# A change to a kernel

A Trainium2 kernel in raw Bass. Each change is traced through the code before it is run; then its result is given, and at the end why.

## The inputs

From the reference program:

~~~python
kernel_name = 'mk_audio_tower_d1_tok_audfeat768_r4_43c7cb'
~~~

The reference program's inputs, by name, type and shape:

~~~text
x: float32 [64, 256, 192]
L0_tok_gamma: float32 [192]
L0_tok_beta: float32 [192]
L0_tok_w: float32 [192]
L0_tok_b: float32 [1]
L0_attn_w_key: float32 [512, 192]
L0_attn_w_value: float32 [512, 192]
L0_attn_w_query: float32 [512, 192]
L0_attn_w_gate: float32 [8, 192]
L0_attn_w_out: float32 [192, 512]
L0_ffn_gate_w: float32 [192, 16]
L0_ffn_gate_b: float32 [16]
L0_ffn_bias: float32 [16]
L0_ffn_Wu: float32 [16, 192, 128]
L0_ffn_bu: float32 [16, 128]
L0_ffn_Wg: float32 [16, 192, 128]
L0_ffn_bg: float32 [16, 128]
L0_ffn_Wd: float32 [16, 128, 192]
L0_ffn_bd: float32 [16, 192]
L0_ffn_sWu: float32 [192, 128]
L0_ffn_sbu: float32 [128]
L0_ffn_sWg: float32 [192, 128]
L0_ffn_sbg: float32 [128]
L0_ffn_sWd: float32 [128, 192]
L0_ffn_sbd: float32 [192]
~~~

## The kernel

This version passes the check below. Parts that the changes do not touch are left out, as marked.

~~~python
from contextlib import ExitStack
import concourse.bass as bass
from concourse import mybir
B, N, D = 64, 256, 192
KEEP = int(N * 0.7)
STEPS = KEEP + KEEP % 2
TILES = STEPS // 2
TPC = 5
CHUNKS = TILES // TPC
CS = 2 * TPC
NH, DK = 8, 64
E, G, HID = 16, 8, 128
TOP = 4
SCALE = 2.5
EPS = 1e-5
DECAY, WRITE = 0.95, 0.1
HD = D // 2
R = CS * NH
CT = TPC * 128
HT = CT // 2
ROUNDS = (STEPS + 7) // 8
XC = 8
XCHUNKS = 128 // XC
XBUF = 3
S0 = STEPS // 2
TOK = TILES * 128
BLK = 256
BT2 = BLK // 128
ROOM = TOK + BLK
BLOCKS = (TOK * TOP - E) // BLK + E
BLOCKS += -BLOCKS % 4
ROWLEN = D + 2 * E
SKIP = 1.0e7
AHEAD = 4
WAW = 2 * 2 * HID
def tower(nc, a, out):
    f32, u32, i32, bf16 = mybir.dt.float32, mybir.dt.uint32, mybir.dt.int32, mybir.dt.bfloat16
    ALU, ACT, AX = mybir.AluOpType, mybir.ActivationFunctionType, mybir.AxisListType
    es = ExitStack()
    with es:
        sb = lambda name, shape, dt=f32: es.enter_context(nc.sbuf_tensor(name, shape, dt))
        pb = lambda name, p, n: es.enter_context(nc.psum_tensor(name, [p, n], f32))
        sem = lambda name: es.enter_context(nc.semaphore(name))
# ... lines 44 to 71 left out
        AT = kv[0:HD, 0:2 * STEPS * NH].rearrange("p (c n) -> p c n", c=2)
        BT = kv[0:HD, 2 * STEPS * NH:4 * STEPS * NH].rearrange("p (c n) -> p c n", c=2)
        W = sb("W", [HD, 2, D])
        taken = [0]
        def in_kv(p, n):
            lo = taken[0]
            taken[0] += n
            assert taken[0] <= 4 * STEPS * NH
            return kv[0:p, lo:lo + n]
# ... lines 81 to 102 left out
        gidx = sb("gidx", [128, TILES + 2 * TPC], u32)
# ... lines 104 to 106 left out
        def in_h(p, x, y):
            lo = spare[0]
            spare[0] += x * y
            assert spare[0] <= TILES * D - 128 * 6
            return h[0:p, lo:lo + x * y].rearrange("p (x y) -> p x y", x=x)
# ... lines 112 to 123 left out
        gcur = [sb(f"gcur{u}", [128, TPC], u32) for u in range(2)]
        hin = [sb(f"hin{u}", [128, TPC, D]) for u in range(2)]
        rows = [sb(f"rows{u}", [128, TPC, ROWLEN]) for u in range(2)]
        slots = [sb(f"slots{u}", [128, TPC, TOP], u32) for u in range(2)]
# ... lines 128 to 133 left out
        P = sb("P", [R, CT])
# ... lines 135 to 151 left out
        picked = sb("picked", [128, (TPC + 1) * E], bf16)
# ... lines 153 to 180 left out
        YW = TPC * TOP * D
        yin = [wall[:, u * YW:(u + 1) * YW].rearrange("p (j n) -> p j n", j=TPC) for u in range(2)]
        fin = hin
        X = [pb("X0", 128, 512), pb("X1", 128, 512)]
        O = [pb("O0", 128, 512), pb("O1", 128, 512)]
        U = [pb("U0", 128, 512), pb("U1", 128, 512)]
        V = [pb("V0", 128, 512), pb("V1", 128, 512)]
        score_d = nc.dram_tensor("score_d", [128, 128], f32, kind="Internal").ap()
        lists = nc.dram_tensor("lists", [E * ROOM + BLK, ROWLEN], f32, kind="Internal").ap()
        yk = nc.dram_tensor("yk", [TOK * TOP, D], f32, kind="Internal").ap()
        row0_d = nc.dram_tensor("row0_d", [1, STEPS], u32, kind="Internal").ap()
# ... lines 192 to 206 left out
        def reach(name, m, k=None):
            per = {**per_chunk, **per_block}[name]
            return per * (m + AHEAD) + (per if k is None else k)
        def wait(eng, name, m, k=None):
            eng.wait_ge(s[name], reach(name, m, k))
        def wait_reg(eng, name, m, k=None):
            wait_alone(eng, s[name], reach(name, m, k))
        def wait_alone(eng, what, count):
            register = eng.to_reg(count)
            eng.wait_ge(s["weights"], NLOAD)
            eng.wait_ge(what, register)
        def pipeline(eng, first, second, third):
            def ahead(i, r, d):
                return i + (r + d) // 4, (r + d) % 4
            def step(i, r, last=4):
                if r + 2 < last:
                    first(*ahead(i, r, 2))
                if r + 1 < last:
                    second(*ahead(i, r, 1))
                if third:
                    third(i, r)
            first(0, 0)
            first(0, 1)
            second(0, 0)
            with eng.Fori(0, BLOCKS // 4 - 1) as i:
                for r in range(4):
                    step(i, r, last=8)
            for r in range(4):
                step(BLOCKS // 4 - 1, r)
        def _bc(ap, pos, n):
            shape = list(ap.shape)
            u = ap.unsqueeze(pos)
            shape.insert(pos, n)
            return u.to_broadcast(shape)
        loads = []
        SCAT = 16 * TPC * TOP
        CREDIT = SCAT // 2
        YSC = 16 * BT2
# ... lines 245 to 247 left out
            def load(dst, src):
                sp.dma_start(dst, src).then_inc(s["weights"], 16)
                loads.append(1)
            def xload(i):
                sp.dma_start(xin[:, i % XBUF, :], a["x"].rearrange("b (u n) d -> (b u) (n d)", u=2)
                             [:, i * XC * D:(i + 1) * XC * D]).then_inc(s[f"x_loaded{i % XBUF}"], 16)
# ... lines 254 to 329 left out
            def load_y(c, u):
                sp.dma_start(yin[u], yrows[bass.ds(c * (TPC * 128), TPC * 128), :].rearrange("(j p) n -> p j n", p=128))\
                    .then_inc(s[f"yl{u}"], 16)
# ... lines 333 to 354 left out
        NLOAD = 16 * len(loads)
        @block.gpsimd
        def _(pool):
            for name, per in {**per_chunk, **per_block}.items():
                pool.sem_inc(s[name], AHEAD * per)
            pool.wait_ge(s["weights"], NLOAD)
            pool.wait_ge(s["var_ready"], 1)
            nc.gpsimd.tensor_tensor(xrs[:, :], xvar[:, :], mhalf[:, :], ALU.pow).then_inc(s["rstd_ready"], 1)
            xrows = a["x"].rearrange("b n d -> (b n) d")
            pool.wait_ge(s["kone_ready"], 1)
            for i in range(2):
                pool.indirect_dma_start(out=x0[:, i, :], out_offset=None, in_=xrows,
                                        in_offset=bass.IndirectOffsetOnAxis(ap=kone[:, i, :], axis=0)).then_inc(s["x0_in"], 16)
            pool.wait_ge(s["x0_mv"], 1)
            nc.gpsimd.tensor_scalar(x0r[:, :], x0mv[:, :, 1], EPS, None, ALU.add).then_inc(s["x0_rstd0"], 1)
            pool.wait_ge(s["x0_rstd0"], 1)
            nc.gpsimd.tensor_tensor(x0r[:, :], x0r[:, :], mhalf[0:S0, 0:2], ALU.pow).then_inc(s["x0_rstd"], 1)
            def gather(u):
                for j in range(TPC):
                    pool.indirect_dma_start(out=hin[u][:, j, :], out_offset=None, in_=xrows,
                                            in_offset=bass.IndirectOffsetOnAxis(ap=gcur[u][:, j:j + 1], axis=0)).then_inc(s[f"gath{u}"], 16)
            pool.wait_ge(s["pad_ready"], 2)
            for u in range(2):
                pool.dma_start(lists[E * ROOM + 128 * u:E * ROOM + 128 * u + 128, :], pad[:, u, :]).then_inc(s[f"scat{u}"], CREDIT)
            for u in range(2):
                pool.wait_ge(s["gcur_done"], AHEAD + 1 + u)
                gather(u)
            with pool.Fori(0, CHUNKS // 2) as i:
                for u in range(2):
                    c = 2 * i + u
                    wait_reg(pool, "h1_done", c)
                    wait_reg(pool, "gcur_done", c + 2)
                    gather(u)
                    wait_reg(pool, "rowx_done", c)
                    wait_reg(pool, "slots_done", c)
                    for k in range(TOP):
                        for j in range(TPC):
                            pool.indirect_dma_start(out=lists, out_offset=bass.IndirectOffsetOnAxis(ap=slots[u][:, j, k:k + 1], axis=0),
                                                    in_=rows[u][:, j, :], in_offset=None).then_inc(s[f"scat{u}"], 16)
            pool.wait_ge(s["table"], 1)
            for u in range(2):
                pool.wait_ge(s[f"scat{u}"], SCAT * (CHUNKS // 2) + CREDIT)
            for e in range(4):
                end = pool.value_load(carryi[0:1, e:e + 1], min_val=0, max_val=E * ROOM)
                pool.dma_start(lists[bass.ds(end, BLK), :].rearrange("(t p) d -> p t d", p=128), pad[:, :, :]).then_inc(s[f"ysc{e}"], YSC)
            with pool.Fori(0, BLOCKS // 4) as i:
                for r in range(4):
                    wait_reg(pool, "b_y", 4 * i + r)
                    for t in range(BT2):
                        pool.indirect_dma_start(out=yk, out_offset=bass.IndirectOffsetOnAxis(ap=dcur[r][:, t:t + 1], axis=0),
                                                in_=yb[r][:, t, :], in_offset=None, bounds_check=TOK * TOP - 1,
                                                oob_is_err=False).then_inc(s[f"ysc{r}"], 16)
            for u in range(2):
                pool.wait_ge(s[f"gath{u}"], 16 * TPC * (CHUNKS // 2 + 1))
            with pool.Fori(1, CHUNKS // 2 + 1) as it:
                for u in range(2):
                    wait_alone(pool, s[f"yl{u}"], 16 * it)
                    y4 = yin[u].rearrange("p j (k d) -> p j k d", k=TOP)
                    nc.gpsimd.tensor_tensor(y4[:, :, 2, :], y4[:, :, 2, :], y4[:, :, 3, :], ALU.add).then_inc(s[f"half_done{u}"], 1)
        @block.vector
        def _(dve):
# ... lines 416 to 422 left out
            v.memset(W[:, :, :], 0.0).then_inc(s["fills"], 1)
            v.memset(picked[:, :], 0.0).then_inc(s["fills"], 1)
            v.memset(wT[:, :], 1.0).then_inc(s["fills"], 1)
            v.memset(ones[:, :], 1.0).then_inc(s["fills"], 1)
# ... lines 427 to 489 left out
            v.tensor_copy(kone[:, :, 0], kidx[:, :]).then_inc(s["kone_ready"], 1)
# ... lines 491 to 511 left out
            def norm(hc, n, c):
                for j in range(TPC):
                    last = v.bn_stats(st[:, j, :], hc[:, j, :])
                last.then_inc(s["st_" + n], 1)
                wait_reg(dve, "st_" + n, c)
                for j in range(TPC):
                    last = v.bn_aggr(mv[:, j, :], st[:, j, :])
                last.then_inc(s["mv_" + n], 1)
                wait(dve, "sd_" + n, c)
                v.reciprocal(rs[:, :], sd[:, :]).then_inc(s["rs_" + n], 1)
                wait(dve, "rs_" + n, c)
                wait(dve, "tp_" + n, c - 1)
                if n == "b":
                    wait(dve, "rowx_done", c - 1)
                for j in range(TPC):
                    last = v.tensor_scalar(xn[n][:, j, :], hc[:, j, :], mv[:, j, 0:1], rs[:, j:j + 1], ALU.subtract, ALU.mult)
                last.then_inc(s["xn_" + n], 1)
            def resident(c):
                return h[:, bass.ds(c * (TPC * D), TPC * D)].rearrange("p (j d) -> p j d", d=D)
            def enter(i, u):
                c = 2 * i + u
                wait_alone(dve, s[f"gath{u}"], 16 * TPC * (i + 1))
                norm(hin[u], "a", c)
                wait(dve, "xn_a", c)
                v.tensor_tensor(hin[u][:, :, :], hin[u][:, :, :], xn["a"][:, :, :], ALU.add).then_inc(s["hx_done"], 1)
            def mask(c):
                for k in range(2):
                    wait(dve, "s_mm", c, k + 1)
                    wait(dve, "w_mm", c - 1)
                    dst = P[:, k * HT:(k + 1) * HT].rearrange("p (t b) -> p t b", b=64)
                    v.tensor_tensor(dst, U[k][0:R, 0:HT].rearrange("p (t b) -> p t b", b=64),
                                    _bc(causal[:, k * TPC:(k + 1) * TPC], 2, 64), ALU.mult).then_inc(s["P_done"], 1)
            def attend(i, u):
                c = 2 * i + u
                wait(dve, "hx_done", c)
                hc = resident(c)
                for j in range(TPC):
                    wait(dve, "o_mm", c, j + 1)
                    v.scalar_tensor_tensor(out=hc[:, j, :], in0=O[j % 2][:, 0:D], scalar=tdecay[:, j:j + 1], in1=hin[u][:, j, :],
                                           op0=ALU.mult, op1=ALU.add).then_inc(s["h1_done"], 1)
            def leave(c):
                wait(dve, "h1_done", c)
                wait(dve, "w_mm", c)
                wait(dve, "W_done", c - 1)
                Wf = W[:, :, :].rearrange("p c d -> p (c d)")
                v.scalar_tensor_tensor(out=Wf, in0=Wf, scalar=DECAY ** CS, in1=O[1][0:HD, 0:2 * D],
                                       op0=ALU.mult, op1=ALU.add).then_inc(s["W_done"], 1)
                norm(resident(c), "b", c)
            def route(i, u, mid):
                c = 2 * i + u
                wait(dve, "lg_mm", c)
                v.tensor_tensor(lg[:, :, :], O[0][:, 0:TPC * E].rearrange("p (j e) -> p j e", e=E), _bc(gb[:, :], 1, TPC), ALU.add)\
                    .then_inc(s["lg_done"], 1)
                wait(dve, "lg_done", c)
                v.tensor_reduce(mx[:, :], lg[:, :, :], AX.X, ALU.max).then_inc(s["mx_done"], 1)
                wait(dve, "mx_done", c)
# ... lines 568 to 613 left out
                last.then_inc(s["ehit_done"], 1)
                wait(dve, "ehit_done", c)
                wait(dve, "pos_mm", c - 1)
                pk = picked[:, 0:TPC * E].rearrange("p (j e) -> p j e", e=E)
                v.tensor_reduce(pk, hit4, AX.X, ALU.max).then_inc(s["picked_done"], 1)
                mid()
                wait(dve, "picked_done", c)
                dve.wait_ge(s[f"scat{u}"], SCAT * i + CREDIT)
                v.scalar_tensor_tensor(out=rows[u][:, :, D:D + E], in0=pk, scalar=SCALE,
                                       in1=prob[:, :, :], op0=ALU.mult, op1=ALU.mult).then_inc(s["wf_done"], 1)
                flat = prod[:, :, :].rearrange("p j (e k) -> p (j e) k", k=TOP)
                hflat = hit[:, :, :].rearrange("p j (e k) -> p (j e) k", k=TOP)
                wait(dve, "slots_done", c - 1)
                v.tensor_tensor(flat, hflat, _bc(rank[:, :], 1, TPC * E), ALU.mult).then_inc(s["rk_prod"], 1)
                wait(dve, "rk_prod", c)
# ... lines 629 to 642 left out
                with nc.allow_low_precision(reason="row numbers: whole, below 2 ** 24"):
                    v.tensor_reduce(slots[u][:, :, :], prod[:, :, :].rearrange("p j (e k) -> p j k e", k=TOP), AX.X, ALU.add)\
                        .then_inc(s["slots_done"], 1)
            def shared_product(c):
                for k in range(2):
                    wait(dve, "su_done", c, k + 1)
                    v.scalar_tensor_tensor(out=ac[:, k, :], in0=V[k][:, 0:HT], scalar=bg[:, E:E + 1], in1=su[:, k, :],
                                           op0=ALU.add, op1=ALU.mult).then_inc(s["ac_done"], 1)
            def shared_out(c):
                hc = resident(c)
                for j in range(TPC):
                    wait(dve, "y_mm", c, j + 1)
                    v.tensor_tensor(hc[:, j, :], O[j % 2][:, 0:D], hc[:, j, :], ALU.add).then_inc(s["h_done"], 1)
            def both(i, u):
                after = (i + 1, 0) if u else (i, 1)
                enter(*after)
                route(i, u, lambda: mask(2 * after[0] + after[1]))
                shared_product(2 * i + u)
                attend(*after)
                shared_out(2 * i + u)
                leave(2 * after[0] + after[1])
            dve.wait_ge(s["fills"], 9)
            enter(0, 0)
            mask(0)
            attend(0, 0)
            leave(0)
            with dve.Fori(0, CHUNKS // 2 - 1) as i:
                both(i, 0)
                both(i, 1)
            both(CHUNKS // 2 - 1, 0)
            route(CHUNKS // 2 - 1, 1, lambda: None)
            shared_product(CHUNKS - 1)
            shared_out(CHUNKS - 1)
            dve.wait_ge(s["carry_done"], CHUNKS + AHEAD)
            step = [0]
            def after(ins):
                step[0] += 1
                ins.then_inc(s["tail_mult"], 1)
                dve.wait_ge(s["tail_mult"], step[0])
# ... lines 682 to 698 left out
            def prepare(i, r):
                b = 4 * i + r
                e = dve.value_load(tabei[0:1, bass.ds(b, 1)], min_val=0, max_val=E - 1)
                wait(dve, "b_up", b - 2)
                v.tensor_copy(wac[r % 2][:, :], wa[:, bass.ds(e * WAW, WAW)]).then_inc(s["b_wa"], 1)
                dve.wait_ge(s[f"xl{r}"], 16 * (i + 1))
                dve.wait_ge(s[f"ysc{r}"], YSC * (i + 1))
                v.tensor_copy(dcur[r][:, :], xb[r][:, :, bass.ds(D + E + e, 1)].rearrange("p t o -> p (t o)"))
                v.tensor_copy(wcur[r][:, :], xb[r][:, :, bass.ds(D + e, 1)].rearrange("p t o -> p (t o)"))
                v.tensor_copy(bcur[r][:, 0:1], bu[:, bass.ds(e, 1)])
                v.tensor_copy(bcur[r][:, 1:2], bg[:, bass.ds(e, 1)]).then_inc(s["b_cur"], 1)
            def product(i, r):
                b = 4 * i + r
                wait(dve, "b_su", b)
                wait(dve, "b_cur", b)
                wait(dve, "b_down", b - 2)
                v.scalar_tensor_tensor(out=acb[r % 2][:, :], in0=U[r % 2][:, BLK:2 * BLK], scalar=bcur[r][:, 1:2],
                                       in1=sub[r % 2][:, :], op0=ALU.add, op1=ALU.mult).then_inc(s["b_ac"], 1)
            def scaled(i, r):
                wait(dve, "b_down", 4 * i + r)
                for t in range(BT2):
                    last = v.tensor_scalar(yb[r][:, t, :], O[r % 2][:, t * D:(t + 1) * D], wcur[r][:, t:t + 1], None, ALU.mult)
                last.then_inc(s["b_y"], 1)
            pipeline(dve, prepare, product, scaled)
            def finish(c, u, it, first):
                if not first:
                    dve.wait_ge(s[f"st{u}"], 32 * it - 32)
                dve.wait_ge(s[f"yl{u}"], 16 * it)
                y4 = yin[u].rearrange("p j (k d) -> p j k d", k=TOP)
                v.tensor_tensor(fin[u][:, :, :], y4[:, :, 0, :], y4[:, :, 1, :], ALU.add).then_inc(s[f"pair_done{u}"], 1)
                dve.wait_ge(s[f"pair_done{u}"], 2 * it - 1)
                v.tensor_tensor(fin[u][:, :, :], fin[u][:, :, :], h[:, bass.ds(c * (TPC * D), TPC * D)].rearrange("p (j d) -> p j d", d=D),
                                ALU.add).then_inc(s[f"pair_done{u}"], 1)
                dve.wait_ge(s[f"pair_done{u}"], 2 * it)
                dve.wait_ge(s[f"half_done{u}"], it)
                v.tensor_tensor(fin[u][:, :, :], fin[u][:, :, :], y4[:, :, 2, :], ALU.add).then_inc(s[f"fin_done{u}"], 1)
            for u in range(2):
                dve.wait_ge(s[f"gath{u}"], 16 * TPC * (CHUNKS // 2 + 1))
            for u in range(2):
                finish(u, u, 1, True)
            with dve.Fori(2, CHUNKS // 2 + 1) as it:
# ... lines 740 to 742 left out
        def _(act):
# ... lines 744 to 751 left out
            for c in range(2):
                last = ac_.activation(wgtb[:, c, :, :], _bc(wgt[:, c, :], 2, HD), ACT.Copy)
            last.then_inc(s["wgtb_ready"], 1)
            for i in range(2):
                act.wait_ge(s["x0_tp"], i + 1)
                ac_.activation(x0T[:, :, i:STEPS:2], X[i][0:HD, 0:256].rearrange("p (c t) -> p c t", c=2)[:, :, 0:S0], ACT.Copy)\
                    .then_inc(s["x0_copied"], 1)
            for hh in range(NH):
                act.wait_ge(s["gate_mm"], hh + 1)
                if hh:
                    act.wait_ge(s["bt_scaled"], 3 * hh)
                ac_.activation(gate[:, :], O[0][0:HD, 0:STEPS], ACT.Sigmoid).then_inc(s["gate_ready"], 1)
                for c in range(2):
                    act.wait_ge(s["at_mm"], 4 * hh + c + 1)
                    dst = AT[:, c, :].rearrange("p (s k) -> p s k", k=NH)[:, :, hh]
                    ac_.activation(dst, U[c][0:HD, 0:STEPS], ACT.Copy).then_inc(s["at_copied"], 1)
            act.wait_ge(s["bt_scaled"], 3 * NH)
            act.wait_ge(s["at_copied"], 2 * NH)
            act.wait_ge(s["odd_moved"], 16)
            act.wait_ge(s["kone_ready"], 1)
            for u in range(2):
                ac_.activation(gcur[u][:, :], gidx[:, u * TPC:(u + 1) * TPC], ACT.Copy).then_inc(s["gcur_done"], 1)
            def spread(n, c):
                wait(act, "mv_" + n, c)
                ac_.activation(sd[:, :], mv[:, :, 1], ACT.Sqrt, bias=epsc[:, :]).then_inc(s["sd_" + n], 1)
            def evac_T(n, c):
                for j in range(TPC):
                    wait(act, "tp_" + n, c, j + 1)
                    ac_.activation(xnT[n][:, :, j * 128:(j + 1) * 128], X[j % 2][0:HD, 0:256].rearrange("p (c t) -> p c t", c=2),
                                   ACT.Copy).then_inc(s["xT_" + n], 1)
            def keys_in(i, u):
                c = 2 * i + u
                wait(act, "ab_tp", c - 1)
                wait(act, "s_mm", c - 1)
                ac_.activation(ATc[:, :, :], AT[:, :, bass.ds(c * R, R)], ACT.Copy)
                ac_.activation(BTc[:, :, :], BT[:, :, bass.ds(c * R, R)], ACT.Copy).then_inc(s["abT_done"], 1)
                act.wait_ge(s[f"gath{u}"], 16 * TPC * (i + 1))
                ac_.activation(gcur[u][:, :], gidx[:, bass.ds((c + 2) * TPC, TPC)], ACT.Copy).then_inc(s["gcur_done"], 1)
            def keys_out(c):
                wait(act, "ab_tp", c)
                wait(act, "w_mm", c - 1)
                ac_.activation(Ac[:, :], O[0][0:R, 0:D], ACT.Copy, scale=DECAY ** CS)
                ac_.activation(Bc[:, :], O[0][0:R, D:2 * D], ACT.Copy).then_inc(s["ab_done"], 1)
            def experts_in(i, u):
                c = 2 * i + u
                wait(act, "up_mm", c - 1)
                evac_T("b", c)
                act.wait_ge(s[f"scat{u}"], SCAT * i + CREDIT)
                ac_.activation(rows[u][:, :, 0:D], xn["b"][:, :, :], ACT.Copy).then_inc(s["rowx_done"], 1)
                wait(act, "sub_done", c)
                ac_.activation(ex[:, :, :], lg[:, :, :], ACT.Exp).then_inc(s["ex_done"], 1)
                for k in range(2):
                    wait(act, "up_mm", c, k + 1)
                    wait(act, "ac_done", c - 1)
                    ac_.activation(su[:, k, :], U[k][:, 0:HT], ACT.Silu, bias=bu[:, E:E + 1]).then_inc(s["su_done"], 1)
            def weights_out(c):
                wait(act, "wT_tp", c)
                wait(act, "y_mm", c - 1)
                ac_.activation(wT[0:E, 0:384], X[0][0:E, 0:384], ACT.Copy)
                ac_.activation(wT[0:E, 384:CT], X[1][0:E, 0:CT - 384], ACT.Copy).then_inc(s["wT_done"], 1)
            def both(i, u):
                after = (i + 1, 0) if u else (i, 1)
                c, n = 2 * i + u, 2 * after[0] + after[1]
                keys_in(*after)
                spread("a", n)
                experts_in(i, u)
                keys_out(n)
                wait(act, "o_mm", n - 1)
                evac_T("a", n)
                weights_out(c)
                spread("b", n)
            keys_in(0, 0)
            keys_out(0)
            spread("a", 0)
            evac_T("a", 0)
            spread("b", 0)
            with act.Fori(0, CHUNKS // 2 - 1) as i:
                both(i, 0)
                both(i, 1)
            both(CHUNKS // 2 - 1, 0)
            experts_in(CHUNKS // 2 - 1, 1)
            weights_out(CHUNKS - 1)
            act.wait_ge(s["tables_set"], 1)
            def prepare(i, r):
                b = 4 * i + r
                e = act.value_load(tabei[0:1, bass.ds(b, 1)], min_val=0, max_val=E - 1)
                wait(act, "b_tp", b)
                wait(act, "b_up", b - 2)
                ac_.activation(xT[r % 2][:, :, :].rearrange("p k (t n) -> p t k n", n=128),
                               X[r % 2][0:HD, :].rearrange("p (t k n) -> p t k n", t=2, k=2), ACT.Copy).then_inc(s["b_xT"], 1)
                wait(act, "b_down", b - 2)
                ac_.activation(wdc[r % 2][:, :], wd[:, bass.ds(e * D, D)], ACT.Copy).then_inc(s["b_wd"], 1)
            def silu(i, r):
                b = 4 * i + r
                wait(act, "b_cur", b)
                wait(act, "b_up", b)
                wait(act, "b_ac", b - 2)
                ac_.activation(sub[r % 2][:, :], U[r % 2][:, 0:BLK], ACT.Silu, bias=bcur[r][:, 0:1]).then_inc(s["b_su"], 1)
            pipeline(act, prepare, silu, None)
        @block.tensor
        def _(pe):
# ... lines 853 to 891 left out
            def keys(c):
                wait(pe, "abT_done", c)
                wait(pe, "h1_done", c - 1)
                wait(pe, "h_done", c - 2)
                for m, src in enumerate((ATc, BTc)):
                    for k in range(2):
                        last = nc.tensor.transpose(O[0][0:R, m * D + k * HD:m * D + (k + 1) * HD], src[:, k, :], ident[0:HD, 0:HD])
                last.then_inc(s["ab_tp"], 1)
            def transposes(n, c):
                wait(pe, "xn_" + n, c)
                for j in range(TPC):
                    if j >= 2:
                        wait(pe, "xT_" + n, c, j - 1)
                    elif n == "a":
                        wait(pe, "xT_b", c - 1)
                    for k in range(2):
                        last = nc.tensor.transpose(X[j % 2][0:HD, k * 128:(k + 1) * 128], xn[n][:, j, k * HD:(k + 1) * HD], ident[:, :])
                    last.then_inc(s["tp_" + n], 1)
            def scores(c):
                wait(pe, "su_done", c - 1)
                for g in range(2):
                    wait(pe, "xT_a", c, 3 if g == 0 else TPC)
                    for k in range(2):
                        last = mm(U[g][0:R, 0:HT], ATc[:, k, :], xnT["a"][:, k, g * HT:(g + 1) * HT], start=(k == 0), stop=(k == 1))
                    last.then_inc(s["s_mm"], 1)
            def outputs(c):
                wait(pe, "ab_done", c)
                wait(pe, "W_done", c - 1)
                for j in range(TPC):
                    wait(pe, "P_done", c, 1 if 128 * (j + 1) <= HT else 2)
                    if j >= 2:
                        wait(pe, "h1_done", c, j - 1)
                    t = slice(j * 128, (j + 1) * 128)
                    for k in range(2):
                        mm(O[j % 2][:, 0:D], xnT["a"][:, k, t], W[:, k, :], start=(k == 0), stop=False)
                    mm(O[j % 2][:, 0:D], P[:, t], Bc[:, :], start=False, stop=True).then_inc(s["o_mm"], 1)
            def state(c, shared):
                if shared:
                    wait(pe, "h_done", c - 1)
                wait(pe, "h1_done", c, TPC - 1)
                for k in range(2):
                    last = mm(O[1][0:HD, k * D:(k + 1) * D], Ac[:, k * HD:(k + 1) * HD], Bc[:, :], start=True, stop=True)
                last.then_inc(s["w_mm"], 1)
            def logits_up(c):
                wait(pe, "xT_b", c)
                wait(pe, "h_done", c - 1)
                for j in range(TPC):
                    for k in range(2):
                        last = mm(O[0][:, j * E:(j + 1) * E], xnT["b"][:, k, j * 128:(j + 1) * 128], gw[:, k, :],
                                  start=(k == 0), stop=(k == 1))
                last.then_inc(s["lg_mm"], 1)
                wait(pe, "ac_done", c - 1)
                wait(pe, "P_done", c)
                wait(pe, "carry_done", c - 1)
                for k in range(2):
                    for bank, w in ((U, swu), (V, swg)):
                        for r in range(2):
                            last = mm(bank[k][:, 0:HT], w[:, r, :], xnT["b"][:, r, k * HT:(k + 1) * HT], start=(r == 0), stop=(r == 1))
                    last.then_inc(s["up_mm"], 1)
            def places(c, u, later):
                wait(pe, "picked_done", c)
                mm(V[1][:, HT:HT + (TPC + 1) * E], earlier[:, :], picked[:, :], start=True, stop=False)
                for i in range(TPC):
                    n = TPC - i
                    last = mm(V[1][:, HT + (i + 1) * E:HT + (TPC + 1) * E].rearrange("p (n e) -> p n e", e=E), ones[:, :],
                              _bc(picked[:, i * E:(i + 1) * E], 1, n), start=False, stop=(i == TPC - 1))
                last.then_inc(s["pos_mm"], 1)
                wait(pe, "wf_done", c)
                if later:
                    wait(pe, "xT_a", c + 1)
                for j in range(TPC):
                    last = nc.tensor.transpose(X[j // 3][0:E, (j % 3) * 128:(j % 3 + 1) * 128], rows[u][:, j, D:D + E], ident[:, :])
                last.then_inc(s["wT_tp"], 1)
            def down(c, later):
                wait(pe, "wT_done", c)
                wait(pe, "ac_done", c)
                acf = ac[:, :, :].rearrange("p k n -> p (k n)")
                for j in range(TPC):
                    if j >= 2:
                        wait(pe, "h_done", c, j - 1)
                    elif later:
                        wait(pe, "h1_done", c + 1)
                    else:
                        wait(pe, "W_done", c)
                    mm(O[j % 2][:, 0:D], acf[:, j * 128:(j + 1) * 128], swd[:, :], start=True, stop=False)
                    mm(O[j % 2][:, 0:D], wT[:, j * 128:(j + 1) * 128], bd[:, :], start=False, stop=True).then_inc(s["y_mm"], 1)
            def both(i, u):
                c = 2 * i + u
                transposes("b", c)
                logits_up(c)
                keys_after(c + 1)
                transposes("a", c + 1)
                scores(c + 1)
                places(c, u, True)
                outputs(c + 1)
                down(c, True)
                state(c + 1, True)
            def keys_after(c):
                wait(pe, "W_done", c - 1)
                wait(pe, "lg_done", c - 1)
                keys(c)
            keys(0)
            transposes("a", 0)
            scores(0)
            outputs(0)
            state(0, False)
            with pe.Fori(0, CHUNKS // 2 - 1) as i:
                both(i, 0)
                both(i, 1)
            both(CHUNKS // 2 - 1, 0)
            transposes("b", CHUNKS - 1)
            logits_up(CHUNKS - 1)
            places(CHUNKS - 1, 1, False)
            down(CHUNKS - 1, False)
            pe.wait_ge(s["h_done"], TPC * (CHUNKS + AHEAD))
            def turn(i, r):
                b = 4 * i + r
                pe.wait_ge(s[f"xl{r}"], 16 * (i + 1))
                wait(pe, "b_xT", b - 2)
                for t in range(BT2):
                    for k in range(2):
                        last = nc.tensor.transpose(X[r % 2][0:HD, (2 * t + k) * 128:(2 * t + k + 1) * 128],
                                                   xb[r][:, t, k * HD:(k + 1) * HD], ident[:, :])
                last.then_inc(s["b_tp"], 1)
            def project(i, r):
                b = 4 * i + r
                wait(pe, "b_xT", b)
# ... lines 1019 to 1024 left out
                last.then_inc(s["b_up"], 1)
            def project_down(i, r):
                b = 4 * i + r
                wait(pe, "b_wd", b)
                wait(pe, "b_ac", b)
                wait(pe, "b_y", b - 2)
                for t in range(BT2):
                    last = mm(O[r % 2][:, t * D:(t + 1) * D], acb[r % 2][:, t * 128:(t + 1) * 128], wdc[r % 2][:, :],
                              start=True, stop=True)
                last.then_inc(s["b_down"], 1)
            pipeline(pe, turn, project, project_down)
_INS = ['x', 'L0_tok_gamma', 'L0_tok_beta', 'L0_tok_w', 'L0_tok_b', 'L0_attn_w_key', 'L0_attn_w_value', 'L0_attn_w_query',
        'L0_attn_w_gate', 'L0_attn_w_out', 'L0_ffn_gate_w', 'L0_ffn_gate_b', 'L0_ffn_bias', 'L0_ffn_Wu', 'L0_ffn_bu', 'L0_ffn_Wg',
        'L0_ffn_bg', 'L0_ffn_Wd', 'L0_ffn_bd', 'L0_ffn_sWu', 'L0_ffn_sbu', 'L0_ffn_sWg', 'L0_ffn_sbg', 'L0_ffn_sWd', 'L0_ffn_sbd']
_TURNED = ('L0_attn_w_gate', 'L0_attn_w_out', 'L0_ffn_bu', 'L0_ffn_bg')
def shape_constants():
# ... lines 1041 to 1045 left out
    return {
# ... lines 1047 to 1049 left out
        "c_wdec": np.tile((WRITE * DECAY ** (-(t % CS + 1.0))).astype(f), (HD, 1)),
# ... lines 1051 to 1053 left out
        "c_rank": np.tile(np.arange(TOP, dtype=f), (128, 1)),
        "c_base": np.tile(np.arange(E, dtype=f) * ROOM, (128, 1)),
        "c_blki": np.arange(BLOCKS, dtype=f)[None, :],
        "c_earlier": np.triu(np.ones((128, 128), f), 1),
        "c_iota": np.tile(np.arange(E, dtype=f), (128, 1)),
    }
def kernel(**inputs):
# ... lines 1061 to 1067 left out
    for name, v in given.items():
        arrays[f"in_{name}"] = v
        aps[name] = nc.dram_tensor(f"in_{name}", v.shape, mybir.dt.from_np(v.dtype), kind="ExternalInput").ap()
    out = nc.dram_tensor("out_0", (B, KEEP, D), mybir.dt.float32, kind="ExternalOutput").ap()
# ... lines 1072 to 1074 left out
~~~

## The check

Each version is built for the chip and then run in the instruction-level simulator with its race detector on. The run must end, and the outputs must be finite and agree with the reference within bounds. A version can fail by a data race, a semaphore race, a deadlock, NaN or inf, wrong values, a read of memory that it has not written, or a refusal by the build. The simulator fills memory that was never written with NaN and refuses most reads of bytes that still belong to an earlier tile.

## Change 1, to the kernel above

~~~diff
--- before.py
+++ after.py
@@ -376,21 +376,27 @@
             pool.wait_ge(s["pad_ready"], 2)
             for u in range(2):
                 pool.dma_start(lists[E * ROOM + 128 * u:E * ROOM + 128 * u + 128, :], pad[:, u, :]).then_inc(s[f"scat{u}"], CREDIT)
-            for u in range(2):
-                pool.wait_ge(s["gcur_done"], AHEAD + 1 + u)
-                gather(u)
-            with pool.Fori(0, CHUNKS // 2) as i:
+            def scatter(c, u):
+                wait_reg(pool, "rowx_done", c)
+                wait_reg(pool, "slots_done", c)
+                for k in range(TOP):
+                    for j in range(TPC):
+                        pool.indirect_dma_start(out=lists, out_offset=bass.IndirectOffsetOnAxis(ap=slots[u][:, j, k:k + 1], axis=0),
+                                                in_=rows[u][:, j, :], in_offset=None).then_inc(s[f"scat{u}"], 16)
+            for c in range(3):
+                wait(pool, "gcur_done", c)
+                if c == 2:
+                    wait(pool, "h1_done", 0)
+                gather(c % 2)
+            with pool.Fori(0, CHUNKS // 2 - 1) as i:
                 for u in range(2):
                     c = 2 * i + u
-                    wait_reg(pool, "h1_done", c)
-                    wait_reg(pool, "gcur_done", c + 2)
-                    gather(u)
-                    wait_reg(pool, "rowx_done", c)
-                    wait_reg(pool, "slots_done", c)
-                    for k in range(TOP):
-                        for j in range(TPC):
-                            pool.indirect_dma_start(out=lists, out_offset=bass.IndirectOffsetOnAxis(ap=slots[u][:, j, k:k + 1], axis=0),
-                                                    in_=rows[u][:, j, :], in_offset=None).then_inc(s[f"scat{u}"], 16)
+                    wait_reg(pool, "h1_done", c + 1)
+                    wait_reg(pool, "gcur_done", c + 3)
+                    gather(1 - u)
+                    scatter(c, u)
+            for u in range(2):
+                scatter(CHUNKS - 2 + u, u)
             pool.wait_ge(s["table"], 1)
             for u in range(2):
                 pool.wait_ge(s[f"scat{u}"], SCAT * (CHUNKS // 2) + CREDIT)
@@ -404,8 +410,7 @@
                         pool.indirect_dma_start(out=yk, out_offset=bass.IndirectOffsetOnAxis(ap=dcur[r][:, t:t + 1], axis=0),
                                                 in_=yb[r][:, t, :], in_offset=None, bounds_check=TOK * TOP - 1,
                                                 oob_is_err=False).then_inc(s[f"ysc{r}"], 16)
-            for u in range(2):
-                pool.wait_ge(s[f"gath{u}"], 16 * TPC * (CHUNKS // 2 + 1))
+            pool.wait_ge(s["gath0"], 16 * TPC * (CHUNKS // 2 + 1))
             with pool.Fori(1, CHUNKS // 2 + 1) as it:
                 for u in range(2):
                     wait_alone(pool, s[f"yl{u}"], 16 * it)
@@ -549,15 +554,15 @@
                     wait(dve, "o_mm", c, j + 1)
                     v.scalar_tensor_tensor(out=hc[:, j, :], in0=O[j % 2][:, 0:D], scalar=tdecay[:, j:j + 1], in1=hin[u][:, j, :],
                                            op0=ALU.mult, op1=ALU.add).then_inc(s["h1_done"], 1)
-            def leave(c):
+            def advance(c):
                 wait(dve, "h1_done", c)
                 wait(dve, "w_mm", c)
                 wait(dve, "W_done", c - 1)
                 Wf = W[:, :, :].rearrange("p c d -> p (c d)")
                 v.scalar_tensor_tensor(out=Wf, in0=Wf, scalar=DECAY ** CS, in1=O[1][0:HD, 0:2 * D],
                                        op0=ALU.mult, op1=ALU.add).then_inc(s["W_done"], 1)
-                norm(resident(c), "b", c)
-            def route(i, u, mid):
+            pk = picked[:, 0:TPC * E].rearrange("p (j e) -> p j e", e=E)
+            def choose(i, u):
                 c = 2 * i + u
                 wait(dve, "lg_mm", c)
                 v.tensor_tensor(lg[:, :, :], O[0][:, 0:TPC * E].rearrange("p (j e) -> p j e", e=E), _bc(gb[:, :], 1, TPC), ALU.add)\
@@ -614,9 +619,9 @@
                 last.then_inc(s["ehit_done"], 1)
                 wait(dve, "ehit_done", c)
                 wait(dve, "pos_mm", c - 1)
-                pk = picked[:, 0:TPC * E].rearrange("p (j e) -> p j e", e=E)
                 v.tensor_reduce(pk, hit4, AX.X, ALU.max).then_inc(s["picked_done"], 1)
-                mid()
+            def place(i, u):
+                c = 2 * i + u
                 wait(dve, "picked_done", c)
                 dve.wait_ge(s[f"scat{u}"], SCAT * i + CREDIT)
                 v.scalar_tensor_tensor(out=rows[u][:, :, D:D + E], in0=pk, scalar=SCALE,
@@ -653,26 +658,35 @@
                 for j in range(TPC):
                     wait(dve, "y_mm", c, j + 1)
                     v.tensor_tensor(hc[:, j, :], O[j % 2][:, 0:D], hc[:, j, :], ALU.add).then_inc(s["h_done"], 1)
-            def both(i, u):
-                after = (i + 1, 0) if u else (i, 1)
-                enter(*after)
-                route(i, u, lambda: mask(2 * after[0] + after[1]))
-                shared_product(2 * i + u)
-                attend(*after)
-                shared_out(2 * i + u)
-                leave(2 * after[0] + after[1])
+            def turn(i, u, enters=True, attends=True):
+                c = 2 * i + u
+                if enters:
+                    enter(i + 1, u)
+                choose(i, u)
+                if attends:
+                    attend(i + u, 1 - u)
+                place(i, u)
+                shared_product(c)
+                if attends:
+                    advance(c + 1)
+                if enters:
+                    mask(c + 2)
+                if attends:
+                    norm(resident(c + 1), "b", c + 1)
+                shared_out(c)
             dve.wait_ge(s["fills"], 9)
             enter(0, 0)
             mask(0)
+            enter(0, 1)
             attend(0, 0)
-            leave(0)
+            advance(0)
+            mask(1)
+            norm(resident(0), "b", 0)
             with dve.Fori(0, CHUNKS // 2 - 1) as i:
-                both(i, 0)
-                both(i, 1)
-            both(CHUNKS // 2 - 1, 0)
-            route(CHUNKS // 2 - 1, 1, lambda: None)
-            shared_product(CHUNKS - 1)
-            shared_out(CHUNKS - 1)
+                turn(i, 0)
+                turn(i, 1)
+            turn(CHUNKS // 2 - 1, 0, enters=False)
+            turn(CHUNKS // 2 - 1, 1, enters=False, attends=False)
             dve.wait_ge(s["carry_done"], CHUNKS + AHEAD)
             step = [0]
             def after(ins):
@@ -779,25 +793,24 @@
                     wait(act, "tp_" + n, c, j + 1)
                     ac_.activation(xnT[n][:, :, j * 128:(j + 1) * 128], X[j % 2][0:HD, 0:256].rearrange("p (c t) -> p c t", c=2),
                                    ACT.Copy).then_inc(s["xT_" + n], 1)
-            def keys_in(i, u):
-                c = 2 * i + u
+            def keys_in(c):
                 wait(act, "ab_tp", c - 1)
                 wait(act, "s_mm", c - 1)
                 ac_.activation(ATc[:, :, :], AT[:, :, bass.ds(c * R, R)], ACT.Copy)
                 ac_.activation(BTc[:, :, :], BT[:, :, bass.ds(c * R, R)], ACT.Copy).then_inc(s["abT_done"], 1)
-                act.wait_ge(s[f"gath{u}"], 16 * TPC * (i + 1))
-                ac_.activation(gcur[u][:, :], gidx[:, bass.ds((c + 2) * TPC, TPC)], ACT.Copy).then_inc(s["gcur_done"], 1)
+            def indices(i, u):
+                act.wait_ge(s[f"gath{u}"], 16 * TPC * i)
+                ac_.activation(gcur[u][:, :], gidx[:, bass.ds((2 * i + u) * TPC, TPC)], ACT.Copy).then_inc(s["gcur_done"], 1)
             def keys_out(c):
                 wait(act, "ab_tp", c)
                 wait(act, "w_mm", c - 1)
                 ac_.activation(Ac[:, :], O[0][0:R, 0:D], ACT.Copy, scale=DECAY ** CS)
                 ac_.activation(Bc[:, :], O[0][0:R, D:2 * D], ACT.Copy).then_inc(s["ab_done"], 1)
-            def experts_in(i, u):
+            def rows_in(i, u):
                 c = 2 * i + u
-                wait(act, "up_mm", c - 1)
-                evac_T("b", c)
                 act.wait_ge(s[f"scat{u}"], SCAT * i + CREDIT)
                 ac_.activation(rows[u][:, :, 0:D], xn["b"][:, :, :], ACT.Copy).then_inc(s["rowx_done"], 1)
+            def experts_in(c):
                 wait(act, "sub_done", c)
                 ac_.activation(ex[:, :, :], lg[:, :, :], ACT.Exp).then_inc(s["ex_done"], 1)
                 for k in range(2):
@@ -809,28 +822,39 @@
                 wait(act, "y_mm", c - 1)
                 ac_.activation(wT[0:E, 0:384], X[0][0:E, 0:384], ACT.Copy)
                 ac_.activation(wT[0:E, 384:CT], X[1][0:E, 0:CT - 384], ACT.Copy).then_inc(s["wT_done"], 1)
-            def both(i, u):
-                after = (i + 1, 0) if u else (i, 1)
-                c, n = 2 * i + u, 2 * after[0] + after[1]
-                keys_in(*after)
-                spread("a", n)
-                experts_in(i, u)
-                keys_out(n)
-                wait(act, "o_mm", n - 1)
-                evac_T("a", n)
+            def turn(i, u, enters=True, attends=True):
+                c = 2 * i + u
+                wait(act, "up_mm", c - 1)
+                evac_T("b", c)
+                rows_in(i, u)
+                if enters:
+                    keys_in(c + 2)
+                    indices(i + 1 + u, 1 - u)
+                    spread("a", c + 2)
+                experts_in(c)
                 weights_out(c)
-                spread("b", n)
-            keys_in(0, 0)
+                if enters:
+                    keys_out(c + 2)
+                    wait(act, "o_mm", c + 1)
+                    evac_T("a", c + 2)
+                if attends:
+                    spread("b", c + 1)
+            keys_in(0)
+            spread("a", 0)
             keys_out(0)
-            spread("a", 0)
             evac_T("a", 0)
+            indices(1, 0)
+            keys_in(1)
+            spread("a", 1)
+            keys_out(1)
+            wait(act, "o_mm", 0)
+            evac_T("a", 1)
             spread("b", 0)
             with act.Fori(0, CHUNKS // 2 - 1) as i:
-                both(i, 0)
-                both(i, 1)
-            both(CHUNKS // 2 - 1, 0)
-            experts_in(CHUNKS // 2 - 1, 1)
-            weights_out(CHUNKS - 1)
+                turn(i, 0)
+                turn(i, 1)
+            turn(CHUNKS // 2 - 1, 0, enters=False)
+            turn(CHUNKS // 2 - 1, 1, enters=False, attends=False)
             act.wait_ge(s["tables_set"], 1)
             def prepare(i, r):
                 b = 4 * i + r
@@ -892,7 +916,6 @@
             def keys(c):
                 wait(pe, "abT_done", c)
                 wait(pe, "h1_done", c - 1)
-                wait(pe, "h_done", c - 2)
                 for m, src in enumerate((ATc, BTc)):
                     for k in range(2):
                         last = nc.tensor.transpose(O[0][0:R, m * D + k * HD:m * D + (k + 1) * HD], src[:, k, :], ident[0:HD, 0:HD])
@@ -903,12 +926,12 @@
                     if j >= 2:
                         wait(pe, "xT_" + n, c, j - 1)
                     elif n == "a":
-                        wait(pe, "xT_b", c - 1)
+                        wait(pe, "wT_done", c - 2)
                     for k in range(2):
                         last = nc.tensor.transpose(X[j % 2][0:HD, k * 128:(k + 1) * 128], xn[n][:, j, k * HD:(k + 1) * HD], ident[:, :])
                     last.then_inc(s["tp_" + n], 1)
             def scores(c):
-                wait(pe, "su_done", c - 1)
+                wait(pe, "su_done", c - 2)
                 for g in range(2):
                     wait(pe, "xT_a", c, 3 if g == 0 else TPC)
                     for k in range(2):
@@ -916,6 +939,7 @@
                     last.then_inc(s["s_mm"], 1)
             def outputs(c):
                 wait(pe, "ab_done", c)
+                wait(pe, "lg_done", c - 1)
                 wait(pe, "W_done", c - 1)
                 for j in range(TPC):
                     wait(pe, "P_done", c, 1 if 128 * (j + 1) <= HT else 2)
@@ -925,14 +949,12 @@
                     for k in range(2):
                         mm(O[j % 2][:, 0:D], xnT["a"][:, k, t], W[:, k, :], start=(k == 0), stop=False)
                     mm(O[j % 2][:, 0:D], P[:, t], Bc[:, :], start=False, stop=True).then_inc(s["o_mm"], 1)
-            def state(c, shared):
-                if shared:
-                    wait(pe, "h_done", c - 1)
+            def state(c):
                 wait(pe, "h1_done", c, TPC - 1)
                 for k in range(2):
                     last = mm(O[1][0:HD, k * D:(k + 1) * D], Ac[:, k * HD:(k + 1) * HD], Bc[:, :], start=True, stop=True)
                 last.then_inc(s["w_mm"], 1)
-            def logits_up(c):
+            def logits_up(c, attends):
                 wait(pe, "xT_b", c)
                 wait(pe, "h_done", c - 1)
                 for j in range(TPC):
@@ -941,14 +963,14 @@
                                   start=(k == 0), stop=(k == 1))
                 last.then_inc(s["lg_mm"], 1)
                 wait(pe, "ac_done", c - 1)
-                wait(pe, "P_done", c)
+                wait(pe, "P_done", c + 1 if attends else c)
                 wait(pe, "carry_done", c - 1)
                 for k in range(2):
                     for bank, w in ((U, swu), (V, swg)):
                         for r in range(2):
                             last = mm(bank[k][:, 0:HT], w[:, r, :], xnT["b"][:, r, k * HT:(k + 1) * HT], start=(r == 0), stop=(r == 1))
                     last.then_inc(s["up_mm"], 1)
-            def places(c, u, later):
+            def places(c, u):
                 wait(pe, "picked_done", c)
                 mm(V[1][:, HT:HT + (TPC + 1) * E], earlier[:, :], picked[:, :], start=True, stop=False)
                 for i in range(TPC):
@@ -957,52 +979,51 @@
                               _bc(picked[:, i * E:(i + 1) * E], 1, n), start=False, stop=(i == TPC - 1))
                 last.then_inc(s["pos_mm"], 1)
                 wait(pe, "wf_done", c)
-                if later:
-                    wait(pe, "xT_a", c + 1)
                 for j in range(TPC):
                     last = nc.tensor.transpose(X[j // 3][0:E, (j % 3) * 128:(j % 3 + 1) * 128], rows[u][:, j, D:D + E], ident[:, :])
                 last.then_inc(s["wT_tp"], 1)
-            def down(c, later):
+            def down(c, enters, attends):
                 wait(pe, "wT_done", c)
                 wait(pe, "ac_done", c)
                 acf = ac[:, :, :].rearrange("p k n -> p (k n)")
                 for j in range(TPC):
                     if j >= 2:
                         wait(pe, "h_done", c, j - 1)
-                    elif later:
+                    elif attends:
                         wait(pe, "h1_done", c + 1)
-                    else:
-                        wait(pe, "W_done", c)
+                        wait(pe, "W_done", c + 1)
+                        if enters:
+                            wait(pe, "ab_done", c + 2)
                     mm(O[j % 2][:, 0:D], acf[:, j * 128:(j + 1) * 128], swd[:, :], start=True, stop=False)
                     mm(O[j % 2][:, 0:D], wT[:, j * 128:(j + 1) * 128], bd[:, :], start=False, stop=True).then_inc(s["y_mm"], 1)
-            def both(i, u):
+            def turn(i, u, enters=True, attends=True):
                 c = 2 * i + u
                 transposes("b", c)
-                logits_up(c)
-                keys_after(c + 1)
-                transposes("a", c + 1)
-                scores(c + 1)
-                places(c, u, True)
-                outputs(c + 1)
-                down(c, True)
-                state(c + 1, True)
-            def keys_after(c):
-                wait(pe, "W_done", c - 1)
-                wait(pe, "lg_done", c - 1)
-                keys(c)
+                logits_up(c, attends)
+                if attends:
+                    outputs(c + 1)
+                places(c, u)
+                if attends:
+                    state(c + 1)
+                if enters:
+                    keys(c + 2)
+                    transposes("a", c + 2)
+                    scores(c + 2)
+                down(c, enters, attends)
             keys(0)
             transposes("a", 0)
             scores(0)
             outputs(0)
-            state(0, False)
+            state(0)
+            keys(1)
+            transposes("a", 1)
+            scores(1)
+            wait(pe, "ab_done", 1)
             with pe.Fori(0, CHUNKS // 2 - 1) as i:
-                both(i, 0)
-                both(i, 1)
-            both(CHUNKS // 2 - 1, 0)
-            transposes("b", CHUNKS - 1)
-            logits_up(CHUNKS - 1)
-            places(CHUNKS - 1, 1, False)
-            down(CHUNKS - 1, False)
+                turn(i, 0)
+                turn(i, 1)
+            turn(CHUNKS // 2 - 1, 0, enters=False)
+            turn(CHUNKS // 2 - 1, 1, enters=False, attends=False)
             pe.wait_ge(s["h_done"], TPC * (CHUNKS + AHEAD))
             def turn(i, r):
                 b = 4 * i + r
~~~

### Trace

1. The hunks in the diff's order.
- Pool head: `gather` for chunks 0, 1, 2, then a `Fori` of `CHUNKS // 2 - 1` trips gathering c+3 and scattering c, then two last scatters. Touches `hin`, `gcur`, `slots`, `rows`, `gath{u}`, `scat{u}`, `h1_done`, `gcur_done`.
- Pool tail: the wait on both `gath{u}` becomes one on `gath0`.
- DVE: `leave` splits into `advance` and `norm`, `route` into `choose` and `place`; a new `turn` and prologue enter two chunks ahead.
- ACT: `keys_in`, `indices`, `rows_in`, `experts_in` and a new `turn`; touches `ATc`, `BTc`, `gcur`, `rows`, `xnT`, `Ac`, `Bc`.
- PE: changed waits in `keys`, `transposes`, `scores`, `outputs`, `state`, `logits_up`, `places`, `down`; new order over banks O, U, X, V.

2. Constants: KEEP = 179, STEPS = 180, TILES = 90, CHUNKS = 18, CT = 640, HT = 320. Old `gather` calls: 2 in the prologue and 9 × 2 in the loop, so 20, ten for each u. One call adds 5 × 16 = 80, so each `gath{u}` ended at 800.

3. New `gather` calls. The prologue calls `gather(c % 2)` for c = 0, 1, 2: two on `gath0`, one on `gath1`. The loop runs i = 0..7 with `gather(1 - u)`: at c = 0 chunk 3 goes to `gath1`, at c = 1 chunk 4 to `gath0`, at c = 15 chunk 18 to `gath0`. Totals: `gath0` = 2 + 8 = 10 calls = 800; `gath1` = 1 + 8 = 9 calls = 720.

4. Do the index lists match? ACT turn c runs `indices(i + 1 + u, 1 - u)`, which is chunk 2(i+1+u)+(1-u) = c+3. For c = 0 it waits `gath1` ≥ 80, which is chunk 1; for c = 1 it waits `gath0` ≥ 160, which is chunk 2. So `gcur` is overwritten only after its last gather has landed. The greatest chunk is 18; `gidx` holds 90 + 10 columns, which is 20 chunks. `gcur_done` reaches c+3 = 18 when Pool needs it.

5. Is `hin` free for each gather? Chunk 2 waits full `h1_done` of chunk 0; chunk c+3 waits `h1_done` of c+1, which had the same buffer. The reader `attend` raises `h1_done` on its last read, so the reuse is ordered.

6. Prologue across engines. ACT `spread("a", 1)` stands before `keys_out(1)`, so DVE `enter(0, 1)` gets `sd_a`. DVE then runs `attend(0, 0)`, which frees PE from `outputs(0)` into `state(0)` and `keys(1)`. PE `keys(1)` raises `ab_tp`, which releases `keys_out(1)`. `mask(1)` waits `s_mm` of 1, from `scores(1)`, after `evac_T("a", 1)`; that evacuation waits `o_mm` of 0. No cycle forms.

7. Steady turn, say c = 6. PE: `transposes("b", 6)`, `logits_up(6)`, `outputs(7)`, `places(6)`, `state(7)`, `keys(8)`, `transposes("a", 8)`, `scores(8)`, `down(6)`. DVE: `enter` 8, `choose` 6, `attend` 7, `place` 6, product, `advance(7)`, `mask(8)`, `norm` b 7, `shared_out(6)`. `outputs(7)` needs `lg_done` of 6 from `choose`, before `attend` in DVE order. `places(6)` follows `outputs(7)`, and DVE reaches `place` only after `attend`, so both advance. `transposes("a", 8)` needs `wT_done` of 6, which ACT raises before `keys_out(8)`. `down(6)` waits `ab_done` of 8, raised before ACT's `evac_T("a", 8)`. This closes without a cycle.

8. O banks. Could `outputs(7)` overwrite logits in O[0]? `wait(pe, "lg_done", c - 1)` stops it. `state(7)` writes O[1] after `h1_done` counts four tiles, so tiles 1 and 3 are read; tile 4 lies in O[0]. `keys(8)` waits for all five. `down(6)` waits `h1_done` of 7, `W_done` of 7 and `ab_done` of 8, so both banks are drained. The explicit `wait(pe, "ab_done", 1)` covers the first `logits_up(0)`.

9. U, X and P. `logits_up(6)` overwrites the scores of 7 in U after `P_done` of 7. `scores(8)` waits `su_done` of 6, so ACT has read U. X holds the wT tiles of 6 until `wait(pe, "wT_done", c - 2)` with c = 8. `transposes("b", 7)` has no bank wait at j < 2, but `scores(8)` waited for all five `xT_a`; in turn 16, without scores, `down(16)` waited `wT_done`. `mask(8)` writes P after `w_mm` of 7, which follows `outputs(7)`; the Trainium skill's TensorE page says matmuls complete in program order. No bank collision appears here.

10. `xnT["a"]` for 8 waits `o_mm` of 7. `Ac` and `Bc` wait `w_mm` of 7. `ATc` waits `ab_tp` and `s_mm` of 7. `W` changes in `advance(7)` after `w_mm` of 7. `xn["b"]` for 7 waits `tp_b` and `rowx_done` of 6. `rows` waits `SCAT * i + CREDIT`. Each has its line.

11. Last turns: c = 16 has no entry; `attend(17)`, `advance(17)` and `norm` b 17 run, as PE `outputs(17)` and `state(17)` do. c = 17 attends nothing, and `logits_up(17, False)` waits `P_done` of 17, already raised. Scatters 16 and 17 follow the Pool loop, so each `scat{u}` gets 9 × SCAT. The Pool wait on `table` and the block phase get their counts.

12. Which waits use the gather totals of step 3? Pool's became `pool.wait_ge(s["gath0"], 16 * TPC * (CHUNKS // 2 + 1))` = 800, met by ten calls. DVE, after `pipeline(dve, prepare, product, scaled)`, still has `for u in range(2): dve.wait_ge(s[f"gath{u}"], 16 * TPC * (CHUNKS // 2 + 1))`. No hunk touches those lines. For u = 0 it is met. For u = 1 it asks 800 where step 3 gives 720.

13. Could another increment supply the missing 80? Pool's `AHEAD` bump covers only `per_chunk` and `per_block` names. `enter` waits `gath{u}` at exactly 80(i+1), with no AHEAD term, so no bump exists on it. The only printed increment is inside `gather`. The left-out lines are unchanged, and the old code reached exactly 800 through ten gathers. So DVE stops before `finish(0, 0, 1, True)`; no `fin_done` is raised and the outputs cannot be stored. No later Pool line adds to `gath1`: its remaining work is the `half_done` additions.

14. Weighing: the pipeline itself is ordered, its riskiest reuse being O[0] in `down`, closed by `ab_done`. The unmet wait of step 12 is certain on every schedule: 720 never reaches 800. The forecast is a hang at the DVE's wait on `gath1` after the block phase.

Verdict before the run: it deadlocks (chance of passing: 3 in 100).

### Result

The version deadlocked.

~~~text
DeadlockException: Deadlock detected!
simulate(): machine quiescent with 6 timeline(s) still parked — deadlock:
  The program has branches, so an instruction said to be still to come may never run.
  Core 0: DVE is stuck at I-3033 (EventSemaphore, just before kernel.py:742): gath1 (Sem147) is 720 and must be >= 800. Everything found on this core that adds to it has run; PL I-641 (DMACopy, kernel.py:374) is the last in program order.
  Core 0: SP is stuck at I-4781 (FusedRegOps, just before kernel.py:331): fin_done0 (Sem162) is 0 and must be >= 1. DVE I-3039 (TensorTensor, kernel.py:748) would add 1, but comes 4 instructions after I-3033, where DVE is stuck; 1 more instruction would add to it.
  Core 0: PE is stuck at I-4737 (EventSemaphore, just after kernel.py:1053): barrier_Pool_Activation_PE_DVE_SP_release (Sem97) is 0 and must be >= 1. PL I-4744 (EventSemaphore) would add 4, but comes 8 instructions after I-1053, where PL is stuck.
  Core 0: PL is stuck at I-1053 (TensorTensor, kernel.py:418): yl0 (Sem158) is 16 and must be >= 32. SP I-423 (DMACopy, kernel.py:331) would add 16, but comes 1 instruction after I-4781, where SP is stuck.
  Core 0: ACT is stuck at I-4735 (EventSemaphore, just after kernel.py:873): barrier_Pool_Activation_PE_DVE_SP_release (Sem97) is 0 and must be >= 1. PL I-4744 (EventSemaphore) would add 4, but comes 8 instructions after I-1053, where PL is stuck.
~~~

## Trying a fix

Steps 12 and 13 found this fault: the message's DVE line has gath1 at 720 against 800. A repair can drop the wait for a tenth `gath1` gather and keep 800 on `gath0`, whose chunk 18 still lands in `fin[0]`; `enter(i + 1, 1)` already waited 720.

~~~diff
--- before.py
+++ after.py
@@ -747,6 +747,5 @@
                 dve.wait_ge(s[f"half_done{u}"], it)
                 v.tensor_tensor(fin[u][:, :, :], fin[u][:, :, :], y4[:, :, 2, :], ALU.add).then_inc(s[f"fin_done{u}"], 1)
-            for u in range(2):
-                dve.wait_ge(s[f"gath{u}"], 16 * TPC * (CHUNKS // 2 + 1))
+            dve.wait_ge(s["gath0"], 16 * TPC * (CHUNKS // 2 + 1))
             for u in range(2):
                 finish(u, u, 1, True)
~~~

DVE now asks only for the 800 that ten `gath0` gathers supply, so `finish` can raise `fin_done0` and SP can go on. The write of `fin[1]` follows the wait at 720 and the reads of chunk 17 on DVE. The tail is unchanged otherwise. The remaining risk is a wrong value or a semaphore race in the new pipeline, which the deadlock kept from a full verdict; it weighs less than the certain stop now removed. Chance of passing: 88 in 100.

The patched version passed the check.

The pass confirms that DVE gets past its gather wait and that the new pipeline ends with agreeing outputs and no race report; the patched version was not run on a chip. The patch cures the fault and gives up neither overlap nor part of the change. Keeping the loop and asking `CHUNKS // 2 + 1 - u` gathers would also have served, but for u = 1 it repeats a count that `enter` already awaited.

## Why change 1 failed

The rule comes from the code and the message: a semaphore wait is met only if the increments that run can add up to it. Before the change both parities had ten `gather` calls, which met the DVE loop. A chip would hang as well, since no instruction supplies the missing increments; the debugging page of the Trainium skill lists an unsatisfiable semaphore wait as a cause of kernel hangs. Chip run: not run.

The trace in hindsight. The forecast was right, by the real cause; steps 3 and 12 decided it, and they hold. Step 13 rested partly on the left-out `per_chunk` and `per_block` tables for the absence of a bump on `gath1`; the reported total settles that. Step 11's claim that the `table` wait and the block phase get their counts also leaned on left-out lines; the message shows Pool and DVE both past them. The ordering closures of steps 5 to 10 agree with the printed waits, and the patched version passed with the race detector on, which settles nothing about the chip.

To carry over. When a software pipeline's prologue or trip count changes, recount the total increments of each parity's semaphore and compare it with every wait on the final total, on every engine, including tail waits that the diff does not touch.
